# A change to a kernel

A Trainium2 kernel in raw Bass. Each change is traced through the code before it is run; then its result is given, and at the end why.

## The inputs

From the reference program:

~~~python
kernel_name = 'mk_conv_attn_hybrid_d2_conv_nchw128_12ba79'
~~~

The reference program's inputs, by name, type and shape:

~~~text
x: float32 [4, 128, 64, 64]
L0_conv_norm_w: float32 [128]
L0_conv_norm_b: float32 [128]
L0_conv_Wq: float32 [128, 128]
L0_conv_bq: float32 [128]
L0_conv_Wk: float32 [128, 128]
L0_conv_bk: float32 [128]
L0_conv_Wv: float32 [128, 128]
L0_conv_bv: float32 [128]
L0_conv_Wo: float32 [128, 128]
L0_conv_bo: float32 [128]
L1_attn_Wq: float32 [128, 128]
L1_attn_bq: float32 [128]
L1_attn_Wk: float32 [128, 128]
L1_attn_bk: float32 [128]
L1_attn_Wv: float32 [128, 128]
L1_attn_bv: float32 [128]
L1_ffn_router_w: float32 [128, 8]
L1_ffn_router_b: float32 [8]
L1_ffn_expert_w: float32 [8, 128, 128]
L1_ffn_expert_b: float32 [8, 128]
~~~

## The kernel

This version passes the check below. Parts that the changes do not touch are left out, as marked.

~~~python
import concourse.bass as bass
from concourse import mybir
from contextlib import ExitStack
def conv_attn_hybrid_kernel(nc, x, norm_w, norm_b, wq, bq, wk, bk, wv, bv_rows, wo, bo,
                            l1_wqT, l1_bq, l1_wkvT, l1_bkv_rows, router_w, router_b_rows,
                            expert_w, expert_b9, c_ident, c_center, c_mean, c_group, c_sel, c_lower,
                            c_edges, out):
    fp32, bf16, fp16, i32 = mybir.dt.float32, mybir.dt.bfloat16, mybir.dt.float16, mybir.dt.int32
    ALU = mybir.AluOpType
    ACT = mybir.ActivationFunctionType
    AX = mybir.AxisListType
    B, C, N = x.shape
    P = 128
    T = 512
    NCH = N // T
    NALL = B * NCH
    KT = N // P
    KG = 1024
    NG = N // KG
    SLOTS = (T // P) * NG
    HQ = 256
# ... lines 22 to 28 left out
    WR = 8
    E = router_w.shape[1]
    GPARTS = 3
    GROW = 32
# ... lines 33 to 35 left out
    XHAT_MAX = float(4 * N) ** 0.5
    TOP = 32768.0
    PTOP = 16384.0
    RSQRT_SEED = float(0x5F3759DF)
# ... lines 40 to 46 left out
    with ctx:
        def sb(name, shape, dt=fp32):
            return ctx.enter_context(nc.sbuf_tensor(name, shape, dt))
        def pb(name, shape):
            return ctx.enter_context(nc.psum_tensor(name, shape, fp32))
        def sem(name):
            return ctx.enter_context(nc.semaphore(name))
        ident = sb("ident", [P, P])
# ... lines 55 to 60 left out
        edges = sb("edges", [P, 2, 4])
        wq_s, wk_s, wvo_s = (sb(n, [P, P]) for n in ("wq_s", "wk_s", "wvo_s"))
        wq1_s = sb("wq1_s", [P, P])
        wkv1_s = sb("wkv1_s", [P, 2 * P])
        cols = sb("cols", [P, 6])
        gw_c, gb_c, bq_c, bk_c, bo_c, bq1_c = (cols[:, i:i + 1] for i in range(6))
        bkv1_s = sb("bkv1_s", [P, 2 * P])
        rw_s = sb("rw_s", [P, E])
        rb_s = sb("rb_s", [P, E])
        ew_s = sb("ew_s", [P, E, P])
# ... lines 71 to 74 left out
        qh, ql = (sb(n, [P, 2, T], fp16) for n in ("qh", "ql"))
# ... lines 76 to 96 left out
        ipw = sb("ipw", [P, 3])
        sc, nsc, vsc = (sb(n, [P, 1]) for n in ("sc", "nsc", "vsc"))
        tt = sb("tt", [P, 2, T])
        xt = [sb(f"xt{k}", [P, T]) for k in range(2)]
        y = sb("y", [P, T])
# ... lines 102 to 110 stand in the diff
        lg, ex, em, gt = (sb(n, [P, 4, E]) for n in ("lg", "ex", "em", "gt"))
        gt4, gr = (sb(n, [P, 4, GPARTS + 1, E]) for n in ("gt4", "gr"))
        lm, es, er = (sb(n, [P, 4]) for n in ("lm", "es", "er"))
        rank = sb("rank", [P, 4, E])
        gparts = sb("gparts", [P, 4, P], bf16)
        gT = sb("gT", [P, T], bf16)
        zg = sb("zg", [P, 2, T])
        osb = zg[:, 1, :]
        ob = sb("ob", [P, T])
        waste = sb("waste", [P, T], bf16)
        above, equal = (y[:, i * 4 * E * E:(i + 1) * 4 * E * E].rearrange("p (a n) -> p a n", a=4) for i in range(2))
        psS = pb("psS", [P, 2, KG])
        psO = pb("psO", [P, T])
        ps0 = pb("ps0", [P, T])
        ps1 = pb("ps1", [P, T])
        ps2 = pb("ps2", [P, T])
        early_loaded, consts_loaded = sem("early_loaded"), sem("consts_loaded")
        consts_made, consts_cast = sem("consts_made"), sem("consts_cast")
        x_loaded = [sem(f"x_loaded{t}") for t in range(NCH)]
        residual_loaded = sem("residual_loaded")
        wv_turned, wvo_made = sem("wv_turned"), sem("wvo_made")
        setup_step, abs_made, bounds_made, bounds_turned, bounds_shared = (
            sem(n) for n in ("setup_step", "abs_made", "bounds_made", "bounds_turned", "bounds_shared"))
        prep_step, group_summed, h_ready = sem("prep_step"), sem("group_summed"), sem("h_ready")
        k_made, k_high, k_low = sem("k_made"), sem("k_high"), sem("k_low")
        q_made, q_high, q_low = sem("q_made"), sem("q_high"), sem("q_low")
        v_made, v_high, v_low = sem("v_made"), sem("v_high"), sem("v_low")
        scores_ready, max_taken, max_joined, parts_scaled, probs_made = (
            sem(n) for n in ("scores_ready", "max_taken", "max_joined", "parts_scaled", "probs_made"))
        total_made, inverse_made, weights_made = sem("total_made"), sem("inverse_made"), sem("weights_made")
        high_split, low_split = sem("high_split"), sem("low_split")
        turned = [sem(f"turned{i}") for i in range(RH)]
        pv_done, heads_copied, layer0_out = (sem(n) for n in ("pv_done", "heads_copied", "layer0_out"))
        tokens_turned, summed, mean_made, squared, rsqrt_step = (
            [sem(f"{n}{k}") for k in range(2)] for n in
# ... lines 146 to 156 stand in the diff
            sem(n) for n in ("gates_turned", "gates_stored", "gate_spread", "gated", "expert_done",
                             "result_ready", "stored"))
        block = ctx.enter_context(nc.Block())
        early = [(cols[:, i:i + 1], a) for i, a in enumerate((norm_w, norm_b, bq, bk, bo))]
        early = [(ident[:, :], c_ident), (wv_s, wv), (wo_s, wo), (bv_s, bv_rows), (wq_s[:, :], wq), (wk_s[:, :], wk)] + early
        early += [(group[:, :], c_group)]
        late = [(dst[:, :], src) for dst, src in (
            (cols[:, 5:6], l1_bq), (lower, c_lower), (wq1_s, l1_wqT), (wkv1_s, l1_wkvT), (bkv1_s, l1_bkv_rows),
            (rw_s, router_w), (rb_s, router_b_rows))]
        late += [(self32, c_sel), (eb_rest, expert_b9), (edges[:, :, :].rearrange("p a n -> p (a n)"), c_edges),
                 (y[:, 0:P], c_center), (ew_s[:, :, :], expert_w.rearrange("e d c -> d e c"))]
        EARLY, CONSTS = 16 * len(early), 16 * len(late)
        def first_slot(n):
            return LEAD + SLOTS * n
        def side_slot(n):
            return first_slot(n) + SIDE_START - SLOTS
        SCORE_AT = {first_slot(n) + i: (n, i) for n in range(NALL) for i in range(SLOTS)}
        KEY_AT = {first_slot(NCH * b) - KEY_LEAD + g: (b, g) for b in range(B) for g in range(NG)}
        QUERY_AT = {max(0, first_slot(n) - QUERY_LEAD): n for n in range(NALL)}
        QUERY_LOW_AT = {slot + 1: n for slot, n in QUERY_AT.items()}
        VALUE_AT = {first_slot(NCH * b) + VALUE_SLOT + 2 * g: (b, g) for b in range(B) for g in range(NG)}
# ... lines 178 to 189 stand in the diff
        STEPS.update({f"spread{e}": (4, e) for e in range(E)})
# ... lines 191 to 201 stand in the diff
        CLOSER[LAST - 2].update({f"spread{e}": (4, (e + 2) // 2 if e else 0) for e in range(E)})
        CLOSER[LAST - 2].update({f"expert{e}": (4, min((e + 3) // 2, 4)) for e in range(E)})
        CLOSER[LAST - 1].update({f"spread{e}": (3, 5 + e) for e in range(E)})
        CLOSER[LAST - 1].update({f"expert{e}": (3, 6 + e) for e in range(E)})
        CLOSER[LAST].update({f"spread{e}": (2 + (14 + e) // SLOTS, (14 + e) % SLOTS) for e in range(E)})
        CLOSER[LAST].update({f"expert{e}": (2 + (15 + e) // SLOTS, (15 + e) % SLOTS) for e in range(E)})
        DUE = {}
        for m in range(NALL):
# ... lines 210 to 212 left out
        END = side_slot(NALL + 2) + 7
        LOAD_AT = {first_slot(NCH * (b - 1) + t) + (-4 if t else 8): (b, t) for b in range(1, B) for t in range(NCH)}
        STAT_AT = {first_slot(NCH * (b - 1) + t) + (STAT_SLOT if t else 12): (b, t) for b in range(1, B) for t in range(NCH)}
        GROUP_AT = {first_slot(NCH * b - 1) + GROUP_SLOT: b for b in range(1, B)}
        NORM_AT = {first_slot(NCH * b - 1) + NORM_SLOT + t: (b, t) for b in range(1, B) for t in range(NCH)}
        TOTAL_AT = {slot: (SLOTS * n + i) // NG for slot, (n, i) in SCORE_AT.items() if i % NG == NG - 1}
        RING = [("group", 0)]
        for slot in range(END):
# ... lines 221 to 231 left out
        def ring_slot(m, i):
            return ((NB + 2) * (m // NCH) + 2 * (m % NCH) + i) % WR
        def t1_of(m):
            return t1[:, m % 2, :] if m < LAST else h[:, 0:T]
        def gate_bank(m):
            return ps2 if m < LAST - 1 else psS[:, m % 2, 0:T]
        @block.sync
        def _(sp):
            def load_x(b, t):
# ... lines 241 to 243 left out
                tile = slice(t * T, (t + 1) * T)
                sp.dma_start(h[:, tile], x[bass.ds(b, 1), :, tile].rearrange("a c n -> (a c) n")).then_inc(x_loaded[t], 16)
            def load_residual(n):
                if n >= 2:
                    sp.wait_ge(t1_ready, n - 1)
                c = n % NCH
                sp.dma_start(tt[:, n % 2, :], x[bass.ds(n // NCH, 1), :, c * T:(c + 1) * T].rearrange("a c n -> (a c) n")
                             ).then_inc(residual_loaded, 16)
            def store(m):
                sp.wait_ge(result_ready, m + 1)
                c = m % NCH
                sp.dma_start(out[bass.ds(m // NCH, 1), :, c * T:(c + 1) * T].rearrange("a c n -> (a c) n"),
# ... lines 256 to 267 left out
            for dst, src in late:
                sp.dma_start(dst, src).then_inc(consts_loaded, 16)
# ... lines 270 to 281 left out
            sp.wait_ge(stored, 16 * NALL)
        def rsqrt_seed(eng, s, step, base, k):
            eng.tensor_scalar(s[1].bitcast(i32), s[0].bitcast(i32), 1, None, ALU.logical_shift_right).then_inc(step, 1)
            eng.wait_ge(step, base + k + 1)
            eng.tensor_scalar(s[3].bitcast(i32), s[1].bitcast(i32), -1.0, RSQRT_SEED, ALU.mult, ALU.add).then_inc(step, 1)
            eng.tensor_scalar(s[0], s[0], -0.5, None, ALU.mult).then_inc(step, 1)
            return k + 3
        def rsqrt_newton(eng, s, step, base, k, halves):
            for _ in range(3):
# ... lines 291 to 295 left out
                eng.tensor_tensor(s[1], s[2], halves, ALU.add).then_inc(step, 1)
# ... lines 297 to 301 left out
        def _(pool):
# ... lines 303 to 307 left out
            def residual(m):
                pool.wait_ge(heads_copied, m + 1)
                pool.wait_ge(residual_loaded, 16 * (m + 1))
                nc.gpsimd.tensor_tensor(tt[:, m % 2, :], osb, tt[:, m % 2, :], ALU.add).then_inc(layer0_out, 1)
            def join_sums(t):
# ... lines 313 to 317 left out
                nc.gpsimd.tensor_tensor(prod[:, p, 0:2], prod[:, p, 0:2], prod[:, p, 2:4], ALU.add).then_inc(total_made, 1)
                pool.wait_ge(total_made, 3 * t + 2)
                nc.gpsimd.tensor_tensor(total[:, p:p + 1], prod[:, p, 0:1], prod[:, p, 1:2], ALU.add).then_inc(total_made, 1)
# ... lines 321 to 325 left out
            def ln_mean(k, m):
                pool.wait_ge(summed[k], m + 1)
                nc.gpsimd.tensor_scalar(nmean[k][:, :], tsum[k][:, :], -1.0 / C, None, ALU.mult).then_inc(mean_made[k], 1)
            def ln_rsqrt(k, m):
                pool.wait_ge(squared[k], m + 1)
# ... lines 331 to 333 left out
                var, square, half, scale = (rsm[k][:, i, :] for i in range(4))
                nc.gpsimd.tensor_scalar(var, tsq[k][:, :], 1.0 / C, LN_EPS, ALU.mult, ALU.add).then_inc(step, 1)
                pool.wait_ge(step, base + 1)
                nc.gpsimd.tensor_tensor(scale, var, exponent[:, :], ALU.pow).then_inc(step, 1)
                nc.gpsimd.tensor_scalar(half, var, -0.5, None, ALU.mult).then_inc(step, 1)
                pool.wait_ge(step, base + 3)
                nc.gpsimd.tensor_tensor(square, scale, scale, ALU.mult).then_inc(step, 1)
                pool.wait_ge(step, base + 4)
                nc.gpsimd.tensor_tensor(square, square, half, ALU.mult).then_inc(step, 1)
                pool.wait_ge(step, base + 5)
                nc.gpsimd.tensor_tensor(square, square, halves[:, :], ALU.add).then_inc(step, 1)
                pool.wait_ge(step, base + 6)
                nc.gpsimd.tensor_tensor(scale, scale, square, ALU.mult).then_inc(step, 1)
# ... lines 347 to 357 stand in the diff
                pool.wait_ge(compared, m + 1)
                nc.gpsimd.tensor_tensor(equal[:, :, :], equal[:, :, :],
                                        lower[:, :].unsqueeze(1).to_broadcast([P, 4, E * E]), ALU.mult).then_inc(tie_step, 1)
                pool.wait_ge(tie_step, m + 1)
                nc.gpsimd.tensor_tensor(above[:, :, :], above[:, :, :], equal[:, :, :], ALU.add).then_inc(tied, 1)
            def gate_parts(m):
# ... lines 364 to 366 left out
                part = [gparts[:, :, :].rearrange("p a (r n) -> p a r n", n=GROW)[:, :, :, q * E:(q + 1) * E]
                        for q in range(GPARTS)]
                nc.gpsimd.tensor_tensor(gt4[:, :, GPARTS, :], gt4[:, :, 0, :],
                                        rsm[1][:, 3, :].unsqueeze(2).to_broadcast([P, 4, E]), ALU.mult).then_inc(part_step, 1)
                pool.wait_ge(part_step, 4 * m + 1)
                nc.gpsimd.tensor_copy(part[0], gt4[:, :, :, :]).then_inc(part_step, 1)
                pool.wait_ge(part_step, 4 * m + 2)
                nc.gpsimd.tensor_tensor(gr[:, :, :, :], gt4[:, :, :, :], part[0], ALU.subtract).then_inc(part_step, 1)
                pool.wait_ge(part_step, 4 * m + 3)
                nc.gpsimd.tensor_copy(part[1], gr[:, :, :, :]).then_inc(part_step, 1)
                pool.wait_ge(part_step, 4 * m + 4)
                nc.gpsimd.tensor_tensor(part[2], gr[:, :, :, :], part[1], ALU.subtract).then_inc(parted, 1)
            def side(due):
                for m in due.get("residual", []):
                    residual(m)
                for m in due.get("turn0", []):
# ... lines 383 to 389 stand in the diff
                for m in due.get("norm1", []):
                    ln_rsqrt(1, m)
                for m in due.get("compare", []):
                    break_ties(m)
# ... lines 394 to 405 left out
        def _(act):
            for dst, src in early:
                act.dma_start(dst, src).then_inc(early_loaded, 16)
            act.wait_ge(early_loaded, EARLY)
            nc.scalar.activation(cabs, cols[:, 0:4], ACT.Abs).then_inc(abs_made, 1)
            for i, src in enumerate((wq_s, wk_s)):
                nc.scalar.activation(wabs[:, i, :], src[:, :], ACT.Abs).then_inc(abs_made, 1)
# ... lines 413 to 416 left out
            nc.scalar.activation(sel[GROWS:GROWS + E * GPARTS, :, :].rearrange("p a n -> p (a n)"), self32, ACT.Copy).then_inc(consts_cast, 1)
            nc.scalar.activation(identb[:, :], ident[:, :], ACT.Copy).then_inc(consts_cast, 1)
            act.wait_ge(setup_step, WEIGHT_STEPS)
            def normalise(b, t):
                if t == 0:
                    act.wait_ge(prep_step, PREP_STEPS * b + PREP_STEPS)
                tile = h[:, t * T:(t + 1) * T]
                nc.scalar.activation(tile, tile, ACT.Identity, bias=gsm[:, 6:7], scale=gsm[:, 5:6]).then_inc(h_ready, 1)
            def key_high(b, g):
                i = NG * b + g
                act.wait_ge(k_made, i + 1)
                nc.scalar.activation(kh[:, g * KG:(g + 1) * KG], bank("keys", i), ACT.Identity, bias=bk_c).then_inc(k_high, 1)
            def query_high(n):
                act.wait_ge(q_made, n + 1)
                nc.scalar.activation(qh[:, n % 2, :], ps1[:, :], ACT.Identity, bias=bq_c).then_inc(q_high, 1)
            def value_high(b, g):
                i = NG * b + g
                act.wait_ge(v_made, i + 1)
                nc.scalar.activation(vh[:, 8 * g:8 * g + 8, :], bank("values", i).rearrange("p (a n) -> p a n", a=8),
                                     ACT.Copy).then_inc(v_high, 1)
            def part_scales(n, i):
                t = (SLOTS * n + i) // NG
                act.wait_ge(max_joined, t + 1)
                nc.scalar.activation(rescale[:, t % 2, :], nb[:, t % 2, :], ACT.Exp, scale=-1.0,
                                     bias=nbm[:, t % 2:t % 2 + 1]).then_inc(parts_scaled, 1)
            def exponentiate(n, i):
# ... lines 443 to 447 left out
                nc.scalar.activation(probs[:, k % RP, :], bank("scores", k), ACT.Exp, scale=sc[:, :],
                                     bias=nb[:, t % 2, g:g + 1],
                                     accum_out=rowsum[:, t % 2, g:g + 1]).then_inc(probs_made, 1)
            def split_high(n, i):
# ... lines 452 to 457 left out
                nc.scalar.activation(split[:, k % RH, 0, :], probs[:, k % RP, :], ACT.Copy,
                                     scale=weight[:, t % 2, g:g + 1]).then_inc(high_split, 1)
            def copy_heads(n):
# ... lines 461 to 463 left out
                nc.scalar.activation(osb, psO[:, :], ACT.Identity, scale=vsc[:, :], bias=bo_c).then_inc(heads_copied, 1)
            def ln_sums(k, m):
                act.wait_ge(tokens_turned[k], m + 1)
                if m and k == 0:
                    act.wait_ge(scaled, m)
                if m and k == 1:
                    act.wait_ge(squared[1], m)
                for u in range(4):
                    part = slice(u * P, (u + 1) * P)
                    last = nc.scalar.activation(xt[k][:, part], ps0[:, part], ACT.Copy, accum_out=tsum[k][:, u:u + 1])
                last.then_inc(summed[k], 1)
            def ln_squares(k, m, dst):
                act.wait_ge(mean_made[k], m + 1)
                if k == 1 and m:
                    act.wait_ge(squared[1], m)
                    act.wait_ge(rsqrt_step[1], RSQRT_STEPS * (m - 1) + 1)
                for u in range(4):
                    part = slice(u * P, (u + 1) * P)
                    last = nc.scalar.activation(dst[:, part], xt[k][:, part], ACT.Square, bias=nmean[k][:, u:u + 1],
                                                accum_out=tsq[k][:, u:u + 1])
# ... lines 484 to 519 stand in the diff
                    act.wait_ge(gate_spread, E * m)
                nc.scalar.activation(gT[:, :], gate_bank(m)[:, 0:T // 2].bitcast(bf16), ACT.Copy).then_inc(gates_stored, 1)
            def side(due):
                for m in due.get("turn0", []):
                    ln_sums(0, m)
                for m in due.get("squares0", []):
                    ln_squares(0, m, y)
                for m in due.get("scale0", []):
# ... lines 528 to 541 stand in the diff
                    store_gates(m)
            for t in range(NCH):
                normalise(0, t)
            for slot in range(END):
                if slot - DELAY in SCORE_AT:
# ... lines 547 to 560 left out
                if slot in CENTRE_AT:
                    store_centred(CENTRE_AT[slot])
# ... lines 563 to 567 left out
        def _(dve):
            v = nc.vector
            def setup():
# ... lines 571 to 577 left out
                link(v.tensor_copy(wv_t, ps0[:, 0:P]))
# ... lines 579 to 581 left out
                link(v.tensor_copy(wvo_s[:, :], ps0[:, P:2 * P]))
                link(v.tensor_tensor(bo_c, bo_c, ps1[:, 1:2], ALU.add))
                dve.wait_ge(abs_made, 1)
                link(v.scalar_tensor_tensor(most, cabs[:, 0:1], XHAT_MAX, cabs[:, 1:2], ALU.mult, ALU.add))
                tile_statistics(0, 4)
                dve.wait_ge(bounds_made, 1)
                link(v.tensor_tensor(bound[:, 0:2], ps0[:, 0:2], cabs[:, 2:4], ALU.add))
                link(v.tensor_copy(bound[:, 2:3], ps0[:, 2:3]))
                tile_statistics(0, 5)
                dve.wait_ge(bounds_turned, 1)
                link(v.tensor_reduce(amr, ps0[0:3, 0:P], AX.X, ALU.max))
                link(v.tensor_scalar(amd, ident[0:3, 0:3], amr, None, ALU.mult))
                tile_statistics(0, 6)
                dve.wait_ge(bounds_shared, 1)
                link(v.tensor_scalar(ag, ps0[:, 0:3], 1e-15, 1.0 / TOP, ALU.max, ALU.mult))
# ... lines 597 to 599 left out
                link(v.tensor_scalar(sc[:, :], ipw[:, 0:1], ipw[:, 1:2], float(C) ** -0.5, ALU.mult, ALU.mult))
# ... lines 601 to 631 left out
            def tile_statistics(b, t):
                dve.wait_ge(x_loaded[t], 16 * (b + 1))
                v.bn_stats(bstats[:, t, :], h[:, t * T:(t + 1) * T]).then_inc(prep_step, 1)
            def channel_statistics(b):
# ... lines 636 to 639 left out
                v.scalar_tensor_tensor(chst[:, 1:2], chst[:, 0:1], chst[:, 0:1], chst[:, 1:2], ALU.mult,
                                       ALU.add).then_inc(prep_step, 1)
# ... lines 642 to 644 left out
            def group_norm(b):
# ... lines 646 to 649 left out
                link(v.tensor_scalar(s[0], s[4], -1.0, GN_EPS, ALU.mult, ALU.add))
# ... lines 651 to 657 left out
            def key_low(b, g):
# ... lines 659 to 661 left out
                v.scalar_tensor_tensor(kl[:, tile], bank("keys", i), bk_c, kh[:, tile], ALU.add,
                                       ALU.subtract).then_inc(k_low, 1)
            def query_low(n):
                dve.wait_ge(q_high, n + 1)
                v.scalar_tensor_tensor(ql[:, n % 2, :], ps1[:, :], bq_c, qh[:, n % 2, :], ALU.add,
# ... lines 667 to 685 left out
                t, g = k // NG, k % NG
                dve.wait_ge(high_split, k + 1)
                v.scalar_tensor_tensor(split[:, k % RH, 1, :], probs[:, k % RP, :], weight[:, t % 2, g:g + 1],
                                       split[:, k % RH, 0, :], ALU.mult, ALU.subtract).then_inc(low_split, 1)
            def invert_total(t):
# ... lines 691 to 707 stand in the diff
                    for part in (1, 2):
                        last = v.tensor_copy(mst[:, ring_slot(m, i + part), :], ps0[:, part * P:(part + 1) * P])
                    last.then_inc(window_added, 1)
                    return
                first = ring_slot(m, i)
                if first + 1 < WR:
                    have = mst[:, first:first + 2, :].rearrange("p a n -> p (a n)")
                    v.tensor_tensor(have, ps0[:, 0:2 * P], have, ALU.add)
                else:
                    for part in (0, 1):
                        have = mst[:, ring_slot(m, i + part), :]
                        v.tensor_tensor(have, ps0[:, part * P:(part + 1) * P], have, ALU.add)
                v.tensor_copy(mst[:, ring_slot(m, i + 2), :], ps0[:, 2 * P:3 * P]).then_inc(window_added, 1)
            def l1_residual(m):
                dve.wait_ge(attended, m + 1)
                v.tensor_tensor(t1_of(m), ps0[:, :], tt[:, m % 2, :], ALU.add).then_inc(t1_ready, 1)
            def gate_chain(m, k0):
                def link(ins):
                    ins.then_inc(gate_step, 1)
                    link.k += 1
                    dve.wait_ge(gate_step, GATE_STEPS * m + link.k)
                link.k = k0
                return link
            def gate_logits(m):
                dve.wait_ge(logits_made, m + 1)
                link = gate_chain(m, 0)
                dve.wait_ge(rsqrt_step[1], RSQRT_STEPS * (m + 1))
                link(v.tensor_tensor(lg[:, :, :], gate_bank(m)[:, 0:4 * E].rearrange("p (a n) -> p a n", a=4),
                                     rsm[1][:, 3, :].unsqueeze(2).to_broadcast([P, 4, E]), ALU.mult))
                link(v.tensor_tensor(lg[:, :, :], lg[:, :, :],
                                     rb_s[:, :].unsqueeze(1).to_broadcast([P, 4, E]), ALU.add))
                link(v.tensor_reduce(lm[:, :].unsqueeze(2), lg[:, :, :], AX.X, ALU.max))
# ... lines 740 to 746 stand in the diff
                v.tensor_tensor(equal[:, :, :].rearrange("p a (e n) -> p a e n", e=E), other, own,
                                ALU.is_equal).then_inc(compared, 1)
            def gate_weights(m):
                dve.wait_ge(tied, m + 1)
                link = gate_chain(m, 4)
                link(v.tensor_reduce(rank[:, :, :].rearrange("p a n -> p (a n)").unsqueeze(2),
                                     above[:, :, :].rearrange("p a (e n) -> p (a e) n", e=E), AX.X, ALU.add))
                dve.wait_ge(exps_made, m + 1)
                link(v.scalar_tensor_tensor(gt[:, :, :], rank[:, :, :], 1.5, ex[:, :, :], ALU.is_lt, ALU.mult))
                link(v.tensor_reduce(es[:, :].unsqueeze(2), gt[:, :, :], AX.X, ALU.add))
                link(v.reciprocal(er[:, :], es[:, :]))
                thrice = [P, 4, GPARTS, E]
                v.tensor_tensor(gt4[:, :, 0:GPARTS, :], gt[:, :, :].unsqueeze(2).to_broadcast(thrice),
                                er[:, :].unsqueeze(2).unsqueeze(3).to_broadcast(thrice), ALU.mult).then_inc(weighed, 1)
                assert link.k == GATE_STEPS, link.k
            def gate_input(m, e):
                dve.wait_ge(gate_spread, E * m + e + 1)
                if e == 1:
                    dve.wait_ge(layer0_out, min(m + 4, NALL))
                if e >= 2:
                    dve.wait_ge(expert_done, E * m + e - 1)
                v.tensor_tensor(zg[:, e % 2, :], ps2[:, :], t1_of(m), ALU.mult).then_inc(gated, 1)
            def result(m):
                dve.wait_ge(expert_done, E * m + E)
                if m:
                    dve.wait_ge(stored, 16 * m)
                v.tensor_tensor(ob[:, :], ps1[:, :], t1_of(m), ALU.add).then_inc(result_ready, 1)
            def side(due):
                for e in range(E):
                    for m in due.get(f"spread{e}", []):
# ... lines 777 to 786 stand in the diff
                    add_windows(m, 1)
                for m in due.get("logits", []):
                    gate_logits(m)
                for m in due.get("compare", []):
                    gate_compare(m)
                for m in due.get("weights", []):
                    gate_weights(m)
                for m in due.get("attend", []):
# ... lines 795 to 805 left out
            for slot in range(END):
# ... lines 807 to 820 left out
                if slot in GROUP_AT:
                    copy_group_statistics(GROUP_AT[slot])
                if slot - 1 in GROUP_AT:
                    group_norm(GROUP_AT[slot - 1])
                if slot in SIDE_AT:
# ... lines 826 to 831 stand in the diff
            pe.wait_ge(early_loaded, EARLY)
            pe.wait_ge(consts_made, 4)
            mm(ps1[:, 0:1], bv_s, ident[:, 0:1], start=True, stop=True)
            nc.tensor.transpose(ps0[:, 0:P], wv_s, ident[:, :]).then_inc(wv_turned, 1)
            pe.wait_ge(setup_step, 2)
            mm(ps1[:, 1:2], wo_s, bv_c, start=True, stop=True)
            mm(ps0[:, P:2 * P], wv_t, wo_s, start=True, stop=True).then_inc(wvo_made, 1)
            pe.wait_ge(abs_made, 4)
            pe.wait_ge(setup_step, 5)
            for i in range(3):
                last = mm(ps0[:, i:i + 1], wabs[:, i, :], most, start=True, stop=True)
            last.then_inc(bounds_made, 1)
            pe.wait_ge(setup_step, 7)
            mm(ps0[0:3, 0:P], bound, ident[:, :], start=True, stop=True).then_inc(bounds_turned, 1)
            pe.wait_ge(setup_step, 9)
            mm(ps0[:, 0:3], ones[0:3, :], amd, start=True, stop=True).then_inc(bounds_shared, 1)
# ... lines 848 to 861 left out
            def group_statistics(b):
                bank_free("group", b)
                pe.wait_ge(prep_step, PREP_STEPS * b + NCH + 2)
                mm(bank("group", b)[:, 0:2], group[:, :], chst[:, :], start=True, stop=True).then_inc(group_summed, 1)
            def project_keys(b, g):
# ... lines 867 to 869 left out
                for u in range(2):
                    last = mm(bank("keys", i)[:, u * T:(u + 1) * T], wk_s[:, :], h[:, g * KG + u * T:g * KG + (u + 1) * T],
                              start=True, stop=True)
                last.then_inc(k_made, 1)
            def project_queries(n):
# ... lines 875 to 878 left out
                mm(ps1[:, :], wq_s[:, :], h[:, c * T:(c + 1) * T], start=True, stop=True).then_inc(q_made, 1)
            def project_values(b, g):
                i = NG * b + g
                bank_free("values", i)
                for u in range(8):
                    at = g * KG + u * P
                    last = mm(bank("values", i)[:, u * P:(u + 1) * P], h[:, at:at + P], wvo_s[:, :], start=True, stop=True)
                last.then_inc(v_made, 1)
            def scores(n, i):
# ... lines 888 to 894 left out
                dst = bank("scores", k)
                query = slice(i // NG * P, (i // NG + 1) * P)
                for q, key, first, final in ((qh, kh, True, False), (qh, kl, False, False), (ql, kh, False, True)):
                    for half in range(KG // T):
                        at = g * KG + half * T
                        last = mm(dst[:, half * T:(half + 1) * T], q[:, n % 2, query], key[:, at:at + T],
                                  start=first, stop=final)
                last.then_inc(scores_ready, 1)
            def values(n, u, s):
# ... lines 904 to 912 left out
                dst = psO[:, u * HQ:(u + 1) * HQ]
                for w in range(4):
                    kt = 4 * s + w
                    high, low = turned_p[:, u, g, kt % 8, :], turned_p[:, u, g, 8 + kt % 8, :]
                    mm(dst, vh[:, kt, :], high, start=(kt == 0), stop=False)
                    mm(dst, vh[:, kt, :], low, start=False, stop=False)
                    last = mm(dst, vl[:, kt, :], high, start=False, stop=(kt == KT - 1))
                last.then_inc(pv_done, 1)
            def turn_tokens(k, m, src, ready):
                pe.wait_ge(ready, m + 1)
                if k == 0 and m >= 2:
                    pe.wait_ge(summed[1], m - 1)
                for u in range(4):
                    last = nc.tensor.transpose(ps0[:, u * P:(u + 1) * P], src[:, u * P:(u + 1) * P], ident[:, :])
                last.then_inc(tokens_turned[k], 1)
# ... lines 928 to 962 stand in the diff
                pe.wait_ge(t1_ready, m + 1)
                pe.wait_ge(centred_stored, 3)
                if m >= LAST - 1:
                    pe.wait_ge(probs_made, SLOTS * NALL)
                elif m:
                    pe.wait_ge(gated, E * m)
                for u in range(4):
                    last = mm(gate_bank(m)[:, u * E:(u + 1) * E], t1_of(m)[:, u * P:(u + 1) * P], rw_s[:, :], start=True, stop=True)
                last.then_inc(logits_made, 1)
            def centre(i):
                pe.wait_ge(consts_loaded, CONSTS)
                pe.wait_ge(consts_cast, 2)
# ... lines 975 to 982 stand in the diff
                for u in range(4):
                    last = nc.tensor.transpose(dst[:, u * P:(u + 1) * P], gparts[:, u, :], identb[:, :])
                last.then_inc(gates_turned, 1)
            def expert_bias(m):
                pe.wait_ge(gates_stored, m + 1)
                pe.wait_ge(q_low, min(m + 6, NALL))
                if m >= LAST - 2:
                    pe.wait_ge(result_ready, m)
                mm(ps1[:, :], eb_s[:, :], gT[:, :], start=True, stop=False)
            def spread_gate(m, e):
# ... lines 993 to 995 left out
                mm(ps2[:, :], sel[:, e, :], gT[:, :], start=True, stop=True).then_inc(gate_spread, 1)
            def expert(m, e):
                pe.wait_ge(gated, E * m + e + 1)
                mm(ps1[:, :], ew_s[:, e, :], zg[:, e % 2, :], start=False, stop=(e == E - 1)).then_inc(expert_done, 1)
            def side(due):
                for m in due.get("bias", []):
# ... lines 1002 to 1009 left out
                for m in due.get("router", []):
                    router(m)
                for m in due.get("gates", []):
                    turn_gates(m)
                for m in due.get("turn0", []):
# ... lines 1015 to 1030 stand in the diff
                    turn_tokens(1, m, t1_of(m), t1_ready)
            group_statistics(0)
            for slot in range(END):
                if slot in SCORE_AT:
                    scores(*SCORE_AT[slot])
# ... lines 1036 to 1043 left out
                if slot in CENTRE_AT:
                    centre(CENTRE_AT[slot])
# ... lines 1046 to 1049 left out
def kernel(**inputs):
# ... lines 1051 to 1060 left out
    b, c, hh, ww = x.shape
    e = inputs["L1_ffn_router_w"].shape[1]
# ... lines 1063 to 1070 left out
    for i in range(e):
        for part in range(3):
            sel[part * e + i, i * 128:(i + 1) * 128] = 1.0
        lower[i, :i] = 1.0
    edges = np.ones((128, 2, 4), f)
    edges[127, 0, 1::2] = 0.0
    edges[0, 1, 0::2] = 0.0
    w1 = "L1_attn_W"
    arrays = {
# ... lines 1080 to 1085 left out
        "l1_wqT": np.ascontiguousarray(arr(w1 + "q").T), "l1_bq": col("L1_attn_bq"),
        "l1_wkvT": np.ascontiguousarray(np.concatenate([arr(w1 + "k").T, arr(w1 + "v").T], axis=1)),
# ... lines 1088 to 1093 left out
        "c_sel": sel, "c_lower": rows(lower), "c_edges": edges.reshape(128, 8),
    }
    nc = bacc.Bacc("TRN2", target_bir_lowering=False, num_devices=1)
    args = [nc.dram_tensor(n, a.shape, mybir.dt.float32, kind="ExternalInput").ap() for n, a in arrays.items()]
# ... lines 1098 to 1101 left out
~~~

## The check

Each version is built for the chip and then run in the instruction-level simulator with its race detector on. The run must end, and the outputs must be finite and agree with the reference within bounds. A version can fail by a data race, a semaphore race, a deadlock, NaN or inf, wrong values, a read of memory that it has not written, or a refusal by the build. The simulator fills memory that was never written with NaN and refuses most reads of bytes that still belong to an earlier tile.

## Change 1, to the kernel above

~~~diff
--- before.py
+++ after.py
@@ -102,9 +102,10 @@
         tsum, nmean, tsq = ([sb(f"{n}{k}", [P, 4]) for k in range(2)] for n in ("tsum", "nmean", "tsq"))
         noff = sb("noff", [P, 4])
         rsm = [sb(f"rsm{k}", [P, 4, 4]) for k in range(2)]
-        q1 = sb("q1", [P, 2, T])
-        k3 = sb("k3", [P, 4, P])
-        v3 = sb("v3", [P, 4, 3, P])
+        z1 = sb("z1", [P, 2, T])
+        z3 = sb("z3", [P, 4, 3, P])
+        bk1_c = sb("bk1_c", [P, 1])
+        gcur = sb("gcur", [P, 2, P])
         mst = sb("mst", [P, WR, P])
         mcur = sb("mcur", [P, 2, P])
         t1 = sb("t1", [P, 2, T])
@@ -146,11 +147,12 @@
             ("tokens_turned", "summed", "mean_made", "squared", "rsqrt_step"))
         offset_made, scaled, norm_turned, normed = (sem(n) for n in ("offset_made", "scaled", "norm_turned", "normed"))
         centred, centred_stored = sem("centred"), sem("centred_stored")
-        l1_q_made, l1_q_stored, l1_kv_made, l1_kv_stored, edges_masked, block_summed, window_added = (
-            sem(n) for n in ("l1_q_made", "l1_q_stored", "l1_kv_made", "l1_kv_stored", "edges_masked",
-                             "block_summed", "window_added"))
-        window_scaled, attended, t1_ready, logits_made, gate_step, exps_made = (
-            sem(n) for n in ("window_scaled", "attended", "t1_ready", "logits_made", "gate_step", "exps_made"))
+        offset_step, edges_masked, block_summed, window_added = (
+            sem(n) for n in ("offset_step", "edges_masked", "block_summed", "window_added"))
+        valued, valued_stored, mixed, mixed_stored, values_folded = (
+            sem(n) for n in ("valued", "valued_stored", "mixed", "mixed_stored", "values_folded"))
+        attended, t1_ready, logits_made, gate_step, exps_made = (
+            sem(n) for n in ("attended", "t1_ready", "logits_made", "gate_step", "exps_made"))
         compared, tie_step, tied, weighed, part_step, parted = (
             sem(n) for n in ("compared", "tie_step", "tied", "weighed", "part_step", "parted"))
         gates_turned, gates_stored, gate_spread, gated, expert_done, result_ready, stored = (
@@ -178,12 +180,11 @@
         PV_AT = {first_slot(n) + PV_START + UNIT * u + s: (n, u, s)
                  for n in range(NALL) for u in range(2) for s in range(UNIT)}
         SIDE_AT = {side_slot(n) + j: (n, j) for n in range(1, NALL + 4) for j in range(SLOTS)}
-        CENTRE_AT = {first_slot(0) + 8 + 2 * i: i for i in range(3)}
+        CENTRE_AT = {first_slot(0) + 8 + 2 * i: i for i in range(5)}
         HEADS_AT = {first_slot(n) + PV_START + 2 * UNIT - 1: n for n in range(NALL)}
         RESIDUAL_AT = {first_slot(n) + SIDE_START - 2: n for n in range(NALL)}
         STEPS = {"residual": (1, 0), "turn0": (1, 1), "squares0": (1, 2), "norm0": (1, 3), "scale0": (1, 5), "back0": (1, 6),
-                 "pair0": (1, 7), "pair1": (1, 8), "queries": (1, 9), "block0": (1, 10), "block1": (1, 11),
-                 "sums": (2, 12), "attend": (2, 13), "turn1": (2, 15), "sums1": (3, 0), "mean1": (3, 0), "squares1": (3, 3),
+                 "edges": (1, 6), "block0": (1, 8), "block1": (1, 9), "valued": (2, 11), "mixed": (2, 12), "attend": (2, 13), "turn1": (2, 15), "sums1": (3, 0), "mean1": (3, 0), "squares1": (3, 3),
                  "norm1": (3, 5), "router": (3, 9), "logits": (3, 10), "compare": (3, 11), "weights": (3, 12),
                  "parts": (3, 13), "gates": (3, 15), "store_gates": (3, 15), "bias": (4, 0), "result": (4, 9),
                  "store": (4, 10)}
@@ -191,11 +192,11 @@
         STEPS.update({f"expert{e}": (4, e + 1) for e in range(E)})
         LAST = NALL - 1
         CLOSER = {LAST - 2: {"weights": (3, 13), "result": (4, 4), "store": (4, 5)},
-                  LAST - 1: {"sums": (2, 12), "attend": (2, 12), "turn1": (2, 13), "sums1": (2, 13), "mean1": (2, 13),
+                  LAST - 1: {"valued": (2, 10), "mixed": (2, 11), "attend": (2, 12), "turn1": (2, 13), "sums1": (2, 13), "mean1": (2, 13),
                              "squares1": (2, 14), "norm1": (2, 15), "router": (3, 0), "logits": (3, 1), "compare": (3, 1),
                              "weights": (3, 2), "parts": (3, 2), "gates": (3, 3), "store_gates": (3, 4), "bias": (3, 5),
                              "result": (3, 13), "store": (3, 13)},
-                  LAST: {"sums": (1, 13), "attend": (1, 14), "turn1": (2, 0), "sums1": (2, 0), "mean1": (2, 0),
+                  LAST: {"valued": (1, 14), "mixed": (1, 14), "attend": (1, 14), "turn1": (2, 0), "sums1": (2, 0), "mean1": (2, 0),
                          "squares1": (2, 1), "norm1": (2, 3), "router": (2, 2), "logits": (2, 5), "compare": (2, 5),
                          "weights": (2, 7), "parts": (2, 7), "gates": (2, 9), "store_gates": (2, 12), "bias": (2, 14),
                          "result": (3, 6), "store": (3, 6)}}
@@ -347,11 +348,13 @@
                 s = [rsm[k][:, i, :] for i in range(4)]
                 if k == 0:
                     pool.wait_ge(rsqrt_step[0], RSQRT_STEPS * (m + 1))
-                    nc.gpsimd.tensor_tensor(noff[:, :], nmean[0][:, :], s[3], ALU.mult).then_inc(offset_made, 1)
+                    nc.gpsimd.tensor_tensor(noff[:, :], nmean[0][:, :], s[3], ALU.mult).then_inc(offset_step, 1)
+                    pool.wait_ge(offset_step, m + 1)
+                    nc.gpsimd.tensor_scalar(noff[:, :], noff[:, :], 1.0, None, ALU.add).then_inc(offset_made, 1)
             def mask_edges(m):
-                pool.wait_ge(l1_kv_stored, 2 * m + 2)
+                pool.wait_ge(scaled, m + 1)
                 for s in (0, 1):
-                    last = nc.gpsimd.tensor_tensor(v3[:, :, 2 * s, :], v3[:, :, 1, :],
+                    last = nc.gpsimd.tensor_tensor(z3[:, :, 2 * s, :], z3[:, :, 1, :],
                                                    edges[:, s, :].unsqueeze(2).to_broadcast([P, 4, P]), ALU.mult)
                 last.then_inc(edges_masked, 1)
             def break_ties(m):
@@ -383,7 +386,7 @@
                     ln_mean(0, m)
                 for m in due.get("norm0", []):
                     ln_rsqrt(0, m)
-                for m in due.get("queries", []):
+                for m in due.get("edges", []):
                     mask_edges(m)
                 for m in due.get("mean1", []):
                     ln_mean(1, m)
@@ -484,36 +487,40 @@
                 last.then_inc(squared[k], 1)
             def ln_scale(m):
                 act.wait_ge(offset_made, m + 1)
+                if m:
+                    act.wait_ge(block_summed, 2 * m)
                 for u in range(4):
                     part = slice(u * P, (u + 1) * P)
-                    last = nc.scalar.activation(y[:, part], xt[0][:, part], ACT.Identity, scale=rsm[0][:, 3, u:u + 1],
+                    last = nc.scalar.activation(z3[:, u, 1, :], xt[0][:, part], ACT.Identity, scale=rsm[0][:, 3, u:u + 1],
                                                 bias=noff[:, u:u + 1])
                 last.then_inc(scaled, 1)
             def ln_store(m):
                 act.wait_ge(norm_turned, m + 1)
-                nc.scalar.activation(y[:, :], ps0[:, :], ACT.Copy).then_inc(normed, 1)
-            def l1_query(m):
-                act.wait_ge(l1_q_made, m + 1)
-                nc.scalar.activation(q1[:, m % 2, :], ps0[:, :], ACT.Identity, bias=bq1_c).then_inc(l1_q_stored, 1)
-            def scale_window(m):
-                act.wait_ge(window_added, 2 * min(m + 2, NALL))
-                if m == LAST:
-                    act.wait_ge(attended, m)
-                first = ring_slot(m, 1)
-                if first + 1 < WR:
-                    last = nc.scalar.activation(mcur[:, :, :], mst[:, first:first + 2, :], ACT.Copy, scale=float(C) ** -0.5)
-                else:
-                    for part in (0, 1):
-                        last = nc.scalar.activation(mcur[:, part, :], mst[:, ring_slot(m, 1 + part), :], ACT.Copy,
-                                                    scale=float(C) ** -0.5)
-                last.then_inc(window_scaled, 1)
+                nc.scalar.activation(z1[:, m % 2, :], ps0[:, :], ACT.Copy).then_inc(normed, 1)
+            def store_valued(m):
+                act.wait_ge(valued, m + 1)
+                nc.scalar.activation(mcur[:, :, :].rearrange("p a n -> p (a n)"), ps0[:, 0:2 * P], ACT.Copy).then_inc(valued_stored, 1)
+            def store_mixed(m):
+                act.wait_ge(mixed, m + 1)
+                nc.scalar.activation(gcur[:, :, :].rearrange("p a n -> p (a n)"), ps0[:, 2 * P:4 * P], ACT.Copy).then_inc(mixed_stored, 1)
             def exp_logits(m):
                 act.wait_ge(gate_step, GATE_STEPS * m + 4)
                 nc.scalar.activation(ex[:, :, :], em[:, :, :], ACT.Exp).then_inc(exps_made, 1)
             def store_centred(i):
                 act.wait_ge(centred, i + 1)
-                dst = ew_s[:, 4 * i:4 * i + 4, :].rearrange("p a n -> p (a n)") if i < 2 else rw_s[:, :]
-                nc.scalar.activation(dst, ps2[:, 0:dst.shape[1]], ACT.Copy).then_inc(centred_stored, 1)
+                if i < 2:
+                    nc.scalar.activation(ew_s[:, 4 * i:4 * i + 4, :].rearrange("p a n -> p (a n)"), ps2[:, :],
+                                         ACT.Copy).then_inc(centred_stored, 1)
+                if i == 2:
+                    nc.scalar.activation(rw_s[:, :], ps2[:, 0:E], ACT.Copy)
+                    nc.scalar.activation(bk1_c[:, :], ps2[:, 2 * E:2 * E + 1], ACT.Copy).then_inc(centred_stored, 1)
+                if i == 3:
+                    act.wait_ge(centred_stored, 3)
+                    nc.scalar.activation(wq1_s[:, :], ps2[:, 0:P], ACT.Identity, scale=float(C), bias=bq1_c)
+                    nc.scalar.activation(wkv1_s[:, 0:P], ps2[:, P:2 * P], ACT.Identity, scale=float(C),
+                                         bias=bk1_c[:, :]).then_inc(centred_stored, 1)
+                if i == 4:
+                    nc.scalar.activation(wq1_s[:, :], ps2[:, 0:P], ACT.Copy, scale=float(C) ** -2.5).then_inc(centred_stored, 1)
             def store_gates(m):
                 act.wait_ge(gates_turned, m + 1)
                 if m >= LAST - 1:
@@ -528,14 +535,14 @@
                     ln_scale(m)
                 for m in due.get("back0", []):
                     ln_store(m)
-                for m in due.get("queries", []):
-                    l1_query(m)
-                for m in due.get("sums", []):
-                    scale_window(m)
                 for m in due.get("sums1", []):
                     ln_sums(1, m)
                 for m in due.get("squares1", []):
                     ln_squares(1, m, waste)
+                for m in due.get("valued", []):
+                    store_valued(m)
+                for m in due.get("mixed", []):
+                    store_mixed(m)
                 for m in due.get("logits", []):
                     exp_logits(m)
                 for m in due.get("store_gates", []):
@@ -691,17 +698,14 @@
                 dve.wait_ge(total_made, 3 * t + 3)
                 p = t % 2
                 v.reciprocal(inverse[:, p:p + 1], total[:, p:p + 1]).then_inc(inverse_made, 1)
-            def l1_keys_values(m, i):
-                dve.wait_ge(l1_kv_made, 2 * m + i + 1)
-                kv = ps0[:, :].rearrange("p (a n) -> p a n", a=2)
-                v.tensor_tensor(k3[:, 2 * i:2 * i + 2, :], kv[:, :, 0:P],
-                                bkv1_s[:, 0:P].unsqueeze(1).to_broadcast([P, 2, P]), ALU.add)
-                v.tensor_tensor(v3[:, 2 * i:2 * i + 2, 1, :], kv[:, :, P:2 * P],
-                                bkv1_s[:, P:2 * P].unsqueeze(1).to_broadcast([P, 2, P]), ALU.add).then_inc(l1_kv_stored, 1)
+            def fold_values():
+                dve.wait_ge(centred_stored, 4)
+                v.scalar_tensor_tensor(wkv1_s[:, P:2 * P], bkv1_s[:, P:2 * P], 1.0 / C, ps2[:, 2 * P:3 * P], ALU.mult,
+                                       ALU.add).then_inc(values_folded, 1)
             def add_windows(m, i):
                 dve.wait_ge(block_summed, 2 * m + i + 1)
                 if m >= 4:
-                    dve.wait_ge(window_scaled, m - 3)
+                    dve.wait_ge(valued, m - 3)
                 if m or i:
                     dve.wait_ge(window_added, 2 * m + i)
                 if m % NCH == 0 and i == 0:
@@ -740,7 +744,7 @@
                 v.tensor_tensor(em[:, :, :], lg[:, :, :], lm[:, :].unsqueeze(2).to_broadcast([P, 4, E]),
                                 ALU.subtract).then_inc(gate_step, 1)
             def gate_compare(m):
-                dve.wait_ge(l1_q_made, min(m + 3, NALL))
+                dve.wait_ge(squared[0], min(m + 3, NALL))
                 grid = [P, 4, E, E]
                 other, own = lg[:, :, :].unsqueeze(2).to_broadcast(grid), lg[:, :, :].unsqueeze(3).to_broadcast(grid)
                 v.tensor_tensor(above[:, :, :].rearrange("p a (e n) -> p a e n", e=E), other, own, ALU.is_gt)
@@ -777,10 +781,6 @@
                         gate_input(m, e)
                 for m in due.get("result", []):
                     result(m)
-                for m in due.get("pair0", []):
-                    l1_keys_values(m, 0)
-                for m in due.get("pair1", []):
-                    l1_keys_values(m, 1)
                 for m in due.get("block0", []):
                     add_windows(m, 0)
                 for m in due.get("block1", []):
@@ -826,6 +826,8 @@
                     side(DUE.get(SIDE_AT[slot], {}))
                 if slot in QUERY_LOW_AT:
                     query_low(QUERY_LOW_AT[slot])
+                if CENTRE_AT.get(slot) == 3:
+                    fold_values()
         @block.tensor
         def _(pe):
             mm = nc.tensor.matmul
@@ -928,35 +930,35 @@
             def turn_norm(m):
                 pe.wait_ge(scaled, m + 1)
                 for u in range(4):
-                    last = nc.tensor.transpose(ps0[:, u * P:(u + 1) * P], y[:, u * P:(u + 1) * P], ident[:, :])
+                    last = nc.tensor.transpose(ps0[:, u * P:(u + 1) * P], z3[:, u, 1, :], ident[:, :])
                 last.then_inc(norm_turned, 1)
-            def l1_queries(m):
-                pe.wait_ge(l1_kv_stored, 2 * m + 2)
-                mm(ps0[:, :], wq1_s[:, :], y[:, :], start=True, stop=True).then_inc(l1_q_made, 1)
-            def l1_keys_values(m, i):
-                pe.wait_ge(normed, m + 1)
-                if i:
-                    pe.wait_ge(l1_kv_stored, 2 * m + 1)
-                for u in range(2):
-                    last = mm(ps0[:, 2 * u * P:2 * (u + 1) * P], y[:, (2 * i + u) * P:(2 * i + u + 1) * P],
-                              wkv1_s[:, :], start=True, stop=True)
-                last.then_inc(l1_kv_made, 1)
             def l1_block(m, i):
                 pe.wait_ge(edges_masked, m + 1)
-                pe.wait_ge(l1_q_stored, m + 1)
+                pe.wait_ge(normed, m + 1)
                 if i:
                     pe.wait_ge(window_added, 2 * m + 1)
                 for u in range(2):
-                    last = mm(ps0[:, 0:3 * P], k3[:, 2 * i + u, :],
-                              v3[:, 2 * i + u, :, :].rearrange("p a n -> p (a n)"), start=(u == 0), stop=(u == 1))
+                    last = mm(ps0[:, 0:3 * P], z3[:, 2 * i + u, 1, :],
+                              z3[:, 2 * i + u, :, :].rearrange("p a n -> p (a n)"), start=(u == 0), stop=(u == 1))
                 last.then_inc(block_summed, 1)
-            def l1_attend(m):
-                pe.wait_ge(window_scaled, m + 1)
+            def l1_values(m):
+                pe.wait_ge(values_folded, 1)
+                pe.wait_ge(window_added, 2 * min(m + 2, NALL))
                 if m:
                     pe.wait_ge(summed[1], m)
-                pe.wait_ge(l1_q_stored, m + 1)
                 for i in range(2):
-                    last = mm(ps0[:, 2 * i * P:2 * (i + 1) * P], mcur[:, i, :], q1[:, m % 2, 2 * i * P:2 * (i + 1) * P],
+                    last = mm(ps0[:, i * P:(i + 1) * P], mst[:, ring_slot(m, 1 + i), :], wkv1_s[:, P:2 * P],
+                              start=True, stop=True)
+                last.then_inc(valued, 1)
+            def l1_mix(m):
+                pe.wait_ge(centred_stored, 5)
+                pe.wait_ge(valued_stored, m + 1)
+                mm(ps0[:, 2 * P:4 * P], wq1_s[:, :], mcur[:, :, :].rearrange("p a n -> p (a n)"),
+                   start=True, stop=True).then_inc(mixed, 1)
+            def l1_attend(m):
+                pe.wait_ge(mixed_stored, m + 1)
+                for i in range(2):
+                    last = mm(ps0[:, 2 * i * P:2 * (i + 1) * P], gcur[:, i, :], z1[:, m % 2, 2 * i * P:2 * (i + 1) * P],
                               start=True, stop=True)
                 last.then_inc(attended, 1)
             def router(m):
@@ -975,8 +977,19 @@
                 pe.wait_ge(setup_step, SETUP_STEPS)
                 if i:
                     pe.wait_ge(centred_stored, i)
-                src = ew_s[:, 4 * i:4 * i + 4, :].rearrange("p a n -> p (a n)") if i < 2 else rw_s[:, :]
-                mm(ps2[:, 0:src.shape[1]], y[:, 0:P], src, start=True, stop=True).then_inc(centred, 1)
+                if i < 2:
+                    last = mm(ps2[:, :], y[:, 0:P], ew_s[:, 4 * i:4 * i + 4, :].rearrange("p a n -> p (a n)"), start=True, stop=True)
+                if i == 2:
+                    mm(ps2[:, 0:E], y[:, 0:P], rw_s[:, :], start=True, stop=True)
+                    last = mm(ps2[:, 2 * E:2 * E + 1], bkv1_s[:, 0:P], ident[:, 0:1], start=True, stop=True)
+                if i == 3:
+                    mm(ps2[:, 0:P], wq1_s[:, :], y[:, 0:P], start=True, stop=True)
+                    mm(ps2[:, P:2 * P], wkv1_s[:, 0:P], y[:, 0:P], start=True, stop=True)
+                    last = mm(ps2[:, 2 * P:3 * P], y[:, 0:P], wkv1_s[:, P:2 * P], start=True, stop=True)
+                if i == 4:
+                    pe.wait_ge(values_folded, 1)
+                    last = mm(ps2[:, 0:P], wkv1_s[:, 0:P], wq1_s[:, :], start=True, stop=True)
+                last.then_inc(centred, 1)
             def turn_gates(m):
                 pe.wait_ge(parted, m + 1)
                 dst = gate_bank(m)[:, 0:T // 2].bitcast(bf16)
@@ -1015,16 +1028,14 @@
                     turn_tokens(0, m, tt[:, m % 2, :], layer0_out)
                 for m in due.get("back0", []):
                     turn_norm(m)
-                for m in due.get("pair0", []):
-                    l1_keys_values(m, 0)
-                for m in due.get("pair1", []):
-                    l1_keys_values(m, 1)
-                for m in due.get("queries", []):
-                    l1_queries(m)
                 for m in due.get("block0", []):
                     l1_block(m, 0)
                 for m in due.get("block1", []):
                     l1_block(m, 1)
+                for m in due.get("valued", []):
+                    l1_values(m)
+                for m in due.get("mixed", []):
+                    l1_mix(m)
                 for m in due.get("attend", []):
                     l1_attend(m)
                 for m in due.get("turn1", []):
~~~

### Trace

1. Hunks in order.
   - Buffers: `q1`, `k3`, `v3` go; `z1`, `z3`, `bk1_c`, `gcur` come.
   - Semaphores: the `l1_q_*`, `l1_kv_*` and `window_scaled` names go; `offset_step`, `valued`, `valued_stored`, `mixed`, `mixed_stored`, `values_folded` come.
   - Schedule: `CENTRE_AT` has five entries; `STEPS` and `CLOSER` gain edges, valued, mixed and lose pairs, queries, sums.
   - Pool: `noff` gets +1.0; `mask_edges` works on `z3`.
   - ACT: `ln_scale` writes `z3`, `ln_store` writes `z1`; `store_valued`, `store_mixed` and a longer `store_centred` are new.
   - DVE: `fold_values` is new; `add_windows` waits on `valued`; `gate_compare` waits on `squared[0]`.
   - PE: `turn_norm`, `l1_block`, `l1_values`, `l1_mix`, `l1_attend` and `centre` 2 to 4 change (ps0, ps2).

2. Space: the old three buffers take 4096+2048+6144 bytes per partition. The new ones take 4096+6144+1024 plus one small column, which is less.

3. Is the algebra equal? A normalised token z has channel sum zero, so z' = z+1 has channel sum C.
   - With the matrix in `y[:, 0:P]` acting as I − 11ᵀ/C, W·z + b equals (W·center + b·1ᵀ/C)·z'.
   - `centre(3)`: `mm(ps2[:, 0:P], wq1_s[:, :], y[:, 0:P])` gives Wq·center as [k, c]; `scale=float(C), bias=bq1_c` makes C times the effective Wq. Keys are alike, with `bk1_c`.
   - `centre(4)` gives [c', c] = C²·WkᵀWq, scaled by C^-2.5, leaving C^-0.5, the factor the removed `scale_window` applied.
   - Values: center·Wvᵀ plus `bkv1_s`/C.
   - `bk1_c`: `bkv1_s[:, 0:P]` against `ident[:, 0:1]` selects row 0, the bias, as a column.
   - The window matrix is symmetric because the edge mask is per token, so `mst` may serve as lhsT directly. valued = M·Wv, mixed = wq1ᵀ·that, attend = gcurᵀ·z1, shape [d, t]. The result matches the old formula up to fp32 rounding.

4. Setup order on ps2, trips i = 2, 3, 4. Each `centre(i)` waits `centred_stored` ≥ i, so ACT has read the bank first.
   - For i=3, DVE also reads: `dve.wait_ge(centred_stored, 4)` puts it after ACT, and `centre(4)` has `pe.wait_ge(values_folded, 1)`. No two engines share the bank at once.
   - The matmuls of one trip use disjoint columns, each `start=True, stop=True`. The Trainium skill's PSUM page says first_mm clears bits, not data, so finished columns survive.
   - ACT overwrites `wq1_s` after `centred` ≥ 4 and again after ≥ 5, when PE has read it. `bk1_c` is written at i=2 and read after `act.wait_ge(centred_stored, 3)`.

5. Does `router(0)`, which waits only `centred_stored` ≥ 3, overwrite ps2 while ACT reads `centre(4)`'s result? It also waits `t1_ready` 1, which needs attended, mixed_stored, and `l1_mix` after `centred_stored` ≥ 5. The bank is free.

6. Does ACT's `ln_squares(0, 0, y)` destroy the centre matrix early? `centre(3)`, the last reader, is at first_slot(0)+14.
   - That write needs heads_copied 1, and `HEADS_AT` is at least PV_START+15 past first_slot(0), with UNIT = 8 from KT = 32.
   - ACT is strict FIFO and has run `store_centred(3)`, with its wait on `centred` 4, before `copy_heads(0)`. PV_START's value is left out, but any non-negative one suffices. `centre(4)` does not read y.

7. y afterwards: `ln_scale` and `ln_store` no longer use it, leaving ACT's squares, the DVE compare, Pool's `break_ties` and the DVE rank in `gate_weights`. `gate_compare(m)` waits squares through m+2. With SLOTS 16, squares0(m+2) sits at side_slot(m+3)+2 and compare(m) at +11, so the wait is met. For LAST-1 and LAST, squares0(LAST) at side_slot(LAST+1)+2 also precedes.
   - The next overwrite, squares0(m+3), waits `mean_made`, issued by Pool after `break_ties(m)` and `gate_parts(m)`. The head of `gate_parts` is left out; its printed body reads `gt4`, which DVE writes after reading `above`.

8. `noff`: Pool waits `offset_step` m+1 between its two ops; there is one increment per m, and `offset_made` still counts m+1. The overwrite for m+1 follows `squared[0]`, which ACT raises after `ln_scale(m)`.

9. `z3`: `ln_scale(m)` waits `block_summed` 2m, so PE's block reads of m-1 are over. `turn_norm(m-1)` is earlier on PE, whose matmuls complete in program order, and Pool's masking precedes through `edges_masked`. `mask_edges` waits `scaled`, which also protects planes 0 and 2. `edges` arrived before: ACT passed `store_centred`, behind PE's wait on CONSTS.

10. `z1` has two halves. `ln_store(m)` overwrites that of m-2. It waits `norm_turned` m+1 at side_slot(m+1)+6, and PE issued attend(m-2) at side_slot(m)+13, earlier. `mcur` and `gcur`: `valued`(m) follows `l1_mix(m-1)` and `mixed`(m) follows `l1_attend(m-1)` on PE, replacing the removed `attended` wait for LAST.

11. `mst`: block i=1 of m writes ring offset 2m+3, reusing 2(m-3)+1, read by `l1_values(m-3)`, yet the printed wait is only `valued` ≥ m-3. Is that one short? DVE also waits `block_summed` 2m+2, and PE issued `l1_values(m-3)` at side_slot(m-1)+11, before block1(m) at side_slot(m+1)+9. In-order completion covers it. At a batch turn (m = NCH = 8), the reused positions 10 to 12 belong to m ≤ 5, also earlier on PE.

12. ps0 through a period: turn0 +1, turn_norm +6 (after `scaled`), blocks +8 and +9 (after `normed`, then `window_added`), values(m-1) +11, mix +12 after `valued_stored`, attend +13 after `mixed_stored`, turn1 +15 after `t1_ready`. `l1_values` waits `window_added` 2·min(m+2, NALL) and `summed[1]` m, so both earlier readers are done.
   - Last trips: values(LAST-1) at side_slot(LAST+1)+10 needs block1(LAST) at +9. turn1 and sums1 are at +13. values, mix and attend(LAST) are at +14 in that order in PE's `side`, and `summed[1]` ≥ LAST was raised at +13.

13. Deadlock in setup? DVE's fold at +14 needs ACT's store at +14, PE's centre at +14, and ACT's store at +12. PE's centre(4) at +16 needs the fold at +14. No printed line makes any of these wait on a later slot.

14. Operands: `fold_values` has one PSUM tensor input; Pool touches only SBUF; the ACT biases are [P,1] columns. All are legal.

15. Weighing: no fault is found. The riskiest new access is DVE's rewrite of `mst` that PE now reads directly, closed by `dve.wait_ge(block_summed, 2 * m + i + 1)` with PE's in-order completion. A residual risk is fp32 cancellation of the added ones shifting a near-tied gate, and hidden lines naming a removed semaphore. The forecast is a pass.

Verdict before the run: it passes the check (chance of passing: 86 in 100).

### Result

The version passed the check. It also gave the right result on a Trainium2 chip.

## Why change 1 passed

A near version failed with a data race:

~~~text
PsumBankConflict: PSUM bank conflict (core 0): Activation READ(ps2) and the earlier DVE READ(ps2) both use PSUM bank 7, partitions 0-31, and nothing orders them: the earlier instruction is DVE instruction #103 and engine Activation is only synchronized with DVE instructions through #101.
[cut]
~~~

From that version to this one:

~~~diff
--- before.py
+++ after.py
@@ -700,5 +700,5 @@
                 v.reciprocal(inverse[:, p:p + 1], total[:, p:p + 1]).then_inc(inverse_made, 1)
             def fold_values():
-                dve.wait_ge(centred, 4)
+                dve.wait_ge(centred_stored, 4)
                 v.scalar_tensor_tensor(wkv1_s[:, P:2 * P], bkv1_s[:, P:2 * P], 1.0 / C, ps2[:, 2 * P:3 * P], ALU.mult,
                                        ALU.add).then_inc(values_folded, 1)
~~~

The tightest place is trip 3 of `centre`. PE writes three column blocks of `ps2` and raises `centred` to 4. `store_centred(3)` on ACT reads columns 0 to 2·P. `fold_values` on DVE reads `ps2[:, 2 * P:3 * P]`. The columns differ but the bank is the same: `psS` takes four banks, and `psO`, `ps0`, `ps1`, `ps2` follow, so `ps2` is bank 7.

The deciding rule is in the Trainium skill's PSUM page: two engines on one bank and quadrant collide, read against read and disjoint columns included.

In this version `dve.wait_ge(centred_stored, 4)` holds DVE until ACT's second read of trip 3 completes. Only that activation carries the increment, and ScalarE is strict FIFO. Then `pe.wait_ge(values_folded, 1)` keeps `centre(4)`, and so ACT's next read, behind the fold.

The near version waited on `centred` 4, the value that also releases ACT. The message reports an Activation read and an earlier DVE read of bank 7 with nothing ordering them. DVE #103 is likely the fold and the ACT read likely one of trip 3; the message does not name the source lines. By the skill page that overlap can raise `PSUM_COLLISION` on the chip; no chip run of the near version is shown.

The trace in hindsight. The forecast was right. Step 4 decided it: it named ACT and DVE on one bank and quoted both waits.

Step 11 is likely false in "reused positions 10 to 12 belong to m ≤ 5". With `NB` = 2·`NCH` = 16, m = 8 writes positions 19, 20 and 21, which reuse 11 to 13, and 13 belongs to m = 6. `l1_values(6)` is still issued earlier on PE, so its conclusion stands. `NB` is left out.

Steps 6, 7 and 11 also rest on left-out values or lines: `UNIT`, `N`, the head of `gate_parts`. The pass settles the doubt about a near-tied gate for the inputs checked.

To carry over. When a change makes a second engine read a PSUM bank that one producer fills, check that its wait proves the first reader's completion and not only the producer's count, even if the columns are disjoint; then check that the next writer waits for the last reader.
